# A change to a kernel

A Trainium2 kernel in raw Bass. Each change is traced through the code before it is run; then its result is given, and at the end why.

## The inputs

From the reference program:

~~~python
kernel_name = 'mk_xattn_seq_d4_seqx_r4_6c2546'
~~~

The reference program's inputs, by name, type and shape:

~~~text
x: float32 [16, 128, 256]
ctx_1024: float32 [16, 128, 256]
mask_BxS2_ik1: int32 [16, 128]
mask_1x1xSxS2_fk1: float32 [1, 1, 128, 128]
mask_Bx1x1xS2_fk0: float32 [16, 1, 1, 128]
mask_SxS_bk1: bool [128, 128]
L0_xattn_Wq: float32 [256, 256]
L0_xattn_Wk: float32 [256, 256]
L0_xattn_Wv: float32 [256, 256]
L0_xattn_Wo: float32 [256, 256]
L0_xattn_W1: float32 [256, 1024]
L0_xattn_b1: float32 [1024]
L0_xattn_W2: float32 [1024, 256]
L0_xattn_b2: float32 [256]
L0_xattn_ln1_g: float32 [256]
L0_xattn_ln1_b: float32 [256]
L0_xattn_ln2_g: float32 [256]
L0_xattn_ln2_b: float32 [256]
L1_xattn_ln1_g: float32 [256]
L1_xattn_ln1_b: float32 [256]
L1_xattn_ln2_g: float32 [256]
L1_xattn_ln2_b: float32 [256]
L1_xattn_ln3_g: float32 [256]
L1_xattn_ln3_b: float32 [256]
L1_xattn_a1_wq: float32 [256, 256]
L1_xattn_a1_wk: float32 [256, 256]
L1_xattn_a1_wv: float32 [256, 256]
L1_xattn_a1_wo: float32 [256, 256]
L1_xattn_a1_bo: float32 [256]
L1_xattn_a2_wq: float32 [256, 256]
L1_xattn_a2_wk: float32 [256, 256]
L1_xattn_a2_wv: float32 [256, 256]
L1_xattn_a2_wo: float32 [256, 256]
L1_xattn_a2_bo: float32 [256]
L1_xattn_ff_w1: float32 [256, 2048]
L1_xattn_ff_b1: float32 [2048]
L1_xattn_ff_w2: float32 [1024, 256]
L1_xattn_ff_b2: float32 [256]
L1_xattn_d_q1: float32 [1]
L1_xattn_d_k1: float32 [1]
L1_xattn_d_v1: float32 [1]
L1_xattn_d_w1: float32 [1]
L1_xattn_d_q2: float32 [1]
L1_xattn_d_k2: float32 [1]
L1_xattn_d_v2: float32 [1]
L1_xattn_d_w2: float32 [1]
L2_xattn_mha1_wq: float32 [256, 256]
L2_xattn_mha1_bq: float32 [256]
L2_xattn_mha1_wk: float32 [256, 256]
L2_xattn_mha1_bk: float32 [256]
L2_xattn_mha1_wv: float32 [256, 256]
L2_xattn_mha1_bv: float32 [256]
L2_xattn_mha1_wo: float32 [256, 256]
L2_xattn_mha1_bo: float32 [256]
L2_xattn_mha2_wq: float32 [256, 256]
L2_xattn_mha2_bq: float32 [256]
L2_xattn_mha2_wk: float32 [256, 256]
L2_xattn_mha2_bk: float32 [256]
L2_xattn_mha2_wv: float32 [256, 256]
L2_xattn_mha2_bv: float32 [256]
L2_xattn_mha2_wo: float32 [256, 256]
L2_xattn_mha2_bo: float32 [256]
L2_xattn_ffn_w1: float32 [256, 1024]
L2_xattn_ffn_b1: float32 [1024]
L2_xattn_ffn_w2: float32 [1024, 256]
L2_xattn_ffn_b2: float32 [256]
L2_xattn_ln1_g: float32 [256]
L2_xattn_ln1_b: float32 [256]
L2_xattn_ln2_g: float32 [256]
L2_xattn_ln2_b: float32 [256]
L2_xattn_ln3_g: float32 [256]
L2_xattn_ln3_b: float32 [256]
L3_xattn_ca_qw: float32 [256, 256]
L3_xattn_ca_qb: float32 [256]
L3_xattn_ca_kw: float32 [256, 256]
L3_xattn_ca_kb: float32 [256]
L3_xattn_ca_vw: float32 [256, 256]
L3_xattn_ca_vb: float32 [256]
L3_xattn_ca_ow: float32 [256, 256]
L3_xattn_ca_ob: float32 [256]
L3_xattn_sa_qw: float32 [256, 256]
L3_xattn_sa_qb: float32 [256]
L3_xattn_sa_kw: float32 [256, 256]
L3_xattn_sa_kb: float32 [256]
L3_xattn_sa_vw: float32 [256, 256]
L3_xattn_sa_vb: float32 [256]
L3_xattn_sa_ow: float32 [256, 256]
L3_xattn_sa_ob: float32 [256]
L3_xattn_w1: float32 [256, 1024]
L3_xattn_b1: float32 [1024]
L3_xattn_w2: float32 [1024, 256]
L3_xattn_b2: float32 [256]
L3_xattn_ln1_g: float32 [256]
L3_xattn_ln1_b: float32 [256]
L3_xattn_ln2_g: float32 [256]
L3_xattn_ln2_b: float32 [256]
L3_xattn_ln3_g: float32 [256]
L3_xattn_ln3_b: float32 [256]
~~~

## The kernel

This version passes the check below. Parts that the changes do not touch are left out, as marked.

~~~python
import concourse.bass as bass
from concourse import mybir
from contextlib import ExitStack
FP32 = mybir.dt.float32
BF16 = mybir.dt.bfloat16
ALU = mybir.AluOpType
ACT = mybir.ActivationFunctionType
AX = mybir.AxisListType
B, S, D, H, FF = 16, 128, 256, 16, 1024
DH = D // H
P = 128
C = D // P
G = 2
ST = 2
NG = B // (G * ST)
T = G * S
FC = FF // P
HC = H // C
HU = 4
US = HU * S
UJ = H // HU
U = G * UJ
MAGIC = 12582912.0
STEPS = [
    [("ctx", {}), ("stage", {}), ("tin", {}), ("local", {}), ("out", {"w": "Wo"}),
     ("norm", {"eps": 1e-5}), ("post", {"g": "L0_ln1_g", "b": "L0_ln1_b"}), ("tin", {"g": "L0_ln1_g", "b": "L0_ln1_b"}),
     ("bias", {"v": "L0_b2"}), ("ffn", {"w1": "W1", "b1": "L0_b1", "w2": "W2", "act": "relu"}),
# ... lines 28 to 51 left out
NL = len(STEPS)
def pieces_of(kind, arg):
    if kind == "att":
        return [("k", 1), ("q", 1), ("v", 1)]
    if kind == "local":
        return [("qk", 1), ("lv", 1)]
    if kind == "out":
# ... lines 59 to 65 left out
def events_of(kind, arg):
# ... lines 67 to 73 left out
    if kind == "ffn":
        ev += ["hid"] * (FC if arg["act"] == "geglu" else FC // 2)
    if kind in ("att", "local"):
        ev.append("mix")
    return ev
KINDS = ["ctx", "stage", "norm", "tin", "bias", "local", "att", "qatt", "mix", "out", "ffn", "geglu", "hid", "yadd", "post"]
PER_PASS = {k: [sum(events_of(*s).count(k) for s in layer) for layer in STEPS] for k in KINDS}
PER_PASS["mix_phase"] = [ST * n for n in PER_PASS["mix"]]
PER_PASS["att_phase"] = [ST * n for n in PER_PASS["att"]]
PER_PASS["qatt_phase"] = [ST * n for n in PER_PASS["qatt"]]
PER_PASS["local_phase"] = [ST * n for n in PER_PASS["local"]]
PER_PASS["masked_phase"] = [ST * sum("mask" in arg for _, arg in layer) for layer in STEPS]
FROM_ONE = ("post", "yadd", "tin", "ffn",  "mix_phase", "att_phase", "local_phase")
BEFORE = {k: [(k in FROM_ONE) + NG * sum(PER_PASS[k][:n]) for n in range(NL + 1)] for k in PER_PASS}
def layer_plan(layer):
    n = {k: 0 for k in KINDS}
    plan, chain, spot = [], [], 0
    for kind, arg in STEPS[layer]:
        for piece, spots in pieces_of(kind, arg):
            chain.append((piece, spot, arg, dict(n)))
            spot += spots
        if kind in ("att", "local"):
            plan += [chain, (kind, arg, dict(n))]
            chain, spot = [], 0
# ... lines 98 to 100 left out
PLAN = [layer_plan(layer) for layer in range(NL)]
# ... lines 102 to 117 left out
AFTER = ("norm", "scale")
# ... lines 119 to 133 left out
def layer_weights():
    def dd(names, pre):
        return [(n, pre + n, D, D) for n in names]
    return [
        dd(["Wq", "Wk", "Wv", "Wo"], "L0_xattn_") + [("W1", "L0_xattn_W1", D, FF), ("W2", "L0_xattn_W2", FF, D)],
        dd(["a1_wq", "a1_wk", "a1_wv", "a1_wo", "a2_wq", "a2_wk", "a2_wv", "a2_wo"], "L1_xattn_")
        + [("ff_w1", "L1_xattn_ff_w1", D, 2 * FF), ("ff_w2", "L1_xattn_ff_w2", FF, D)],
        dd(["mha1_wq", "mha1_wk", "mha1_wv", "mha1_wo", "mha2_wq", "mha2_wk", "mha2_wv", "mha2_wo"], "L2_xattn_")
        + [("ffn_w1", "L2_xattn_ffn_w1", D, FF), ("ffn_w2", "L2_xattn_ffn_w2", FF, D)],
        dd(["ca_qw", "ca_kw", "ca_vw", "ca_ow", "sa_qw", "sa_kw", "sa_vw", "sa_ow"], "L3_xattn_")
        + [("w1", "L3_xattn_w1", D, FF), ("w2", "L3_xattn_w2", FF, D)],
    ]
WEIGHTS = layer_weights()
COLUMNS = [("L0_ln1_g", D), ("L0_ln1_b", D), ("L0_b1", FF)] \
# ... lines 148 to 152 left out
ROWS = ["L0_ln1_g", "L0_ln1_b", "L0_b2", "L0_ln2_g", "L0_ln2_b", "L1_a1_bo", "L1_a2_bo", "L1_ff_b2",
        "L2_mha1_bo", "L2_mha1_bv", "L2_ln1_g", "L2_ln1_b", "L2_mha2_bo", "L2_mha2_bv", "L2_ln2_g", "L2_ln2_b",
        "L2_ffn_b2", "L2_ln3_g", "L2_ln3_b", "L3_ca_ob", "L3_ca_vb", "L3_sa_ob", "L3_sa_vb", "L3_b2"]
DELTAS = ["d_q1", "d_k1", "d_v1", "d_w1", "d_q2", "d_k2", "d_v2", "d_w2"]
def program(nc, a, out):
    ctx = ExitStack()
    with ctx:
        def sb(name, shape, dt=FP32):
            return ctx.enter_context(nc.sbuf_tensor(name, shape, dt))
        def two(name, shape, dt=FP32):
            return [sb(f"{name}{st}", shape, dt) for st in range(ST)]
        def sem(name):
            return ctx.enter_context(nc.semaphore(name))
        w_slot = [sb("w_slot0", [P, C * 4 * 2 * D + 2 * C * FF]), sb("w_slot1", [P, C * 8 * D + C * 2 * FF + FC * D])]
        x_all = sb("x_all", [P, B, D])
        xn = two("xn", [P, G, D])
        ctx_in = two("ctx_in", [P, G, D])
        hT = two("hT", [P, C, T])
        cT = two("cT", [P, C, T])
        QT = two("QT", [P, C, T])
        KT = two("KT", [P, C, T])
        V = two("V", [P, G, H, DH + 1])
        O = two("O", [P, G, D])
        OT = two("OT", [P, C, T])
        QKb = two("QKb", [P, 2, C, T], BF16)
        QTb = [b[:, 0] for b in QKb]
        KTb = [b[:, 1] for b in QKb]
        xc = [b[:, :, :, :].rearrange("p a c t -> p (a c t)").bitcast(FP32).rearrange("p (g d) -> p g d", g=G) for b in QKb]
        Vb = two("Vb", [P, G, D], BF16)
        hid = sb("hid", [P, FC, T])
        gate = sb("gate", [P, 2, T])
        NP = 8
        NK = 4
        work = sb("work", [P, (NP + NK + 2) * US + US])
        ident = sb("ident", [P, P])
        ident_b = sb("ident_b", [P, P], BF16)
        own_head = sb("own_head", [P, HC])
        own_head_b = sb("own_head_b", [P, HC], BF16)
        vrows = sb("vrows", [P, P])
        vcols = sb("vcols", [P, P])
        vcols_q = sb("vcols_q", [P, P])
        rows = sb("rows", [P, len(ROWS), D])
        look = sb("look", [P, S])
        pad = sb("pad", [P, B, S])
        drop_in = sb("drop_in", [P, S], mybir.dt.uint8)
        drop = sb("drop", [P, S])
        live = sb("live", [P, 3])
        keep_in = sb("keep_in", [P, B], mybir.dt.int32)
        keep = sb("keep", [P, B])
        deltas = sb("deltas", [P, 8])
        rdeltas = sb("rdeltas", [P, 8])
        score_scale = sb("score_scale", [P, 2])
        out_scale = sb("out_scale", [P, 2])
        neg_half = sb("neg_half", [P, G])
        stats = two("stats", [P, G, 6])
        meanvar = two("meanvar", [P, G, 2])
        vareps = two("vareps", [P, G])
        rstd = two("rstd", [P, G])
        shifts = sb("shifts", [P, U * HU])
        rowsums = sb("rowsums", [P, U * HU])
        rowmax = sb("rowmax", [P, G, H])
        rowsum = sb("rowsum", [P, 2, H])
        rowinv = sb("rowinv", [P, 2, H])
        winv = sb("winv", [P, 2, HU])
        oinv = sb("oinv", [P, G, H])
        prob = [work[:, US * n:US * (n + 1)] for n in range(NP)]
        KB = [work[:, US * (NP + n):US * (NP + 1 + n)] for n in range(NK)]
        PT = [work[:, US * (NP + NK + n):US * (NP + NK + 1 + n)] for n in range(2)]
        probb = [work[:, US * (NP + NK + 2) + US // 2 * n:US * (NP + NK + 2) + US // 2 * (n + 1)].bitcast(BF16) for n in range(2)]
        KBb = [k[:, 0:US // 2].bitcast(BF16) for k in KB]
        PTb = [p[:, 0:US // 2].bitcast(BF16) for p in PT]
        HALF = D * H // 2
        prodA, prodB, prodD = [work[:, HALF * n:HALF * (n + 1)] for n in range(3)]
        E = work[:, 3 * HALF:3 * HALF + G * D].rearrange("p (g d) -> p g d", g=G)
        V0 = [work[:, 3 * HALF + (1 + st) * G * D:3 * HALF + (2 + st) * G * D].rearrange("p (g h d) -> p g h d", g=G, h=H) for st in range(ST)]
        ps = ctx.enter_context(nc.psum_tensor("ps", [P, 8, 512], FP32))
        def bank(n, width=512):
            return ps[:, n, 0:width]
        one, other = bank(6), bank(7)
        once = """keep_loaded keep_ready more_tables vrows_loaded rows_loaded small_loaded x_first x_rest stored waits_passed live_step
            ident_zeroed ident_ready own_set own_half own_ready consts_ready vcols_ps tables_ready
            KB_ready scores_ps masked max_ready shift_ready exp_ready inv_ready winv_ready weighted rounded prob_ready
            PT_ps PT_ready o_ps oinv_ready o_ready
            A_low A_high E_low_ps E_high E_max E_shift E_exp E_sum E_inv E_ready B_low B_high O_high""".split()
        s = {n: sem(n) for n in once}
        per_stream = """ctx_loaded ctx_ps ctx_ready xc_ready xn_ready tin_ps hT_ready stats_ready moments_ready eps_added rstd_ready
            scaled_in post_done bias_done yadd_done y_ps q_ps k_ps v_ps q_ready k_ready v_ready quant_a quant_b
            ot_ps ot_ready hid_ps gate_ps gate_ready hid_ready qk_ps lv_ps locQ_ready locK_ready locV_ready""".split()
        c = [{n: sem(f"{n}{st}") for n in per_stream} for st in range(ST)]
        w_att = [sem(f"w_att{n}") for n in range(NL)]
        w_ffn = [sem(f"w_ffn{n}") for n in range(NL)]
        def use(kind, layer, g, k):
            n = PER_PASS[kind][layer]
            return g * n + (BEFORE[kind][layer] + k)
        def phase(kind, layer, g, mix, st):
            return use(kind + "_phase", layer, g, ST * mix + st)
        def masked_phase(layer, g, mix, st):
            return use("masked_phase", layer, g, (ST * mix if PER_PASS["masked_phase"][layer] > ST else 0) + st)
        weight = []
        for layer in range(NL):
            at, table = 0, {}
            for name, arg, k, n in WEIGHTS[layer]:
                size = k // P * n
                table[name] = w_slot[layer % 2][:, at:at + size].rearrange("p (c n) -> p c n", n=n)
                at += size
            weight.append(table)
        col_at, at = {}, 0
        for name, size in COLUMNS:
            col_at[name] = (at, size // P)
            at += size // P
        n_cols = at
        def col(name, c, table=vcols):
            return table[:, col_at[name][0] + c:col_at[name][0] + c + 1]
        def row(name):
            return rows[:, ROWS.index(name), :]
        def src_of(name):
            return a[name[0:3] + "xattn_" + name[3:]]
        def seq(g, st, j=0):
            return g * (ST * G) + (st * G + j)
        def x_of(g, st, j):
            return x_all[:, bass.ds(seq(g, st, j), 1), :]
        def tok(j):
            return slice(j * S, (j + 1) * S)
        def wait_apart(eng, signal, value):
            eng.wait_ge(signal, value)
            eng.sem_inc(s["waits_passed"], 1)
        def passes(eng, emit_mix, emit_piece, late, before_last=lambda layer: None):
            def chain(layer, g, st, number):
                return [(spot, emit_piece(layer, g, st), piece, arg, n) for piece, spot, arg, n in PLAN[layer][2 * number]]
            def joined(layer, g, after, st):
                return join(layer, after[0], emit_piece(layer, g, st), emit_piece(*after, st))
            def attend(layer, g, st, mix, pieces):
                kind, arg, n = PLAN[layer][2 * mix + 1]
                together(emit_mix(kind, layer, g, st, arg, n, mix), STEPS_OF[kind], pieces, late)
            def one_pass(layer, g, after):
                n_mix = len(PLAN[layer]) // 2
                for m in range(n_mix):
                    if m:
                        attend(layer, g, 0, m, chain(layer, g, 1, m))
                    attend(layer, g, 1, m, joined(layer, g, after, 0) if m == n_mix - 1 and after else chain(layer, g, 0, m + 1))
                if after:
                    attend(*after, 0, 0, joined(layer, g, after, 1))
                else:
                    together(None, 0, chain(layer, g, 1, n_mix), late)
            together(None, 0, chain(0, 0, 0, 0), late)
            attend(0, 0, 0, 0, chain(0, 0, 1, 0))
            for layer in range(NL):
                with eng.Fori(0, NG - 1) as g:
                    one_pass(layer, g, (layer, g + 1))
                before_last(layer)
                one_pass(layer, NG - 1, (layer + 1, 0) if layer + 1 < NL else None)
        N_SMALL = 3 + len(DELTAS)
        block = ctx.enter_context(nc.Block())
        @block.sync
        def _(sp):
            ctx_view = a["ctx_1024"].rearrange("b p d -> p b d")
            x_view = a["x"].rearrange("b p d -> p b d")
            out_view = out.rearrange("b p d -> p b d")
            first = ST * G
            def load_weights(layer, which=None):
                for name, arg, k, n in WEIGHTS[layer]:
                    kind = "att" if n == D and k == D else "ffn"
                    if which not in (None, kind):
                        continue
                    done = w_att[layer] if kind == "att" else w_ffn[layer]
                    sp.dma_start(weight[layer][name], a[arg].rearrange("(c p) n -> p c n", p=P)).then_inc(done, 16)
            def load_ctx(t, g):
                for st in range(ST):
                    sp.wait_ge(c[st]["ctx_ps"], t)
                    sp.dma_start(ctx_in[st][:, :, :], ctx_view[:, bass.ds(seq(g, st), G), :]).then_inc(c[st]["ctx_loaded"], 16)
            sp.dma_start(x_all[:, 0:first, :], x_view[:, 0:first, :]).then_inc(s["x_first"], 16)
            for st in range(ST):
                sp.dma_start(ctx_in[st][:, :, :], ctx_view[:, st * G:(st + 1) * G, :]).then_inc(c[st]["ctx_loaded"], 16)
            sp.dma_start(keep_in[:, :], a["mask_BxS2_ik1"]).then_inc(s["keep_loaded"], 16)
            load_weights(0, "att")
            for name, size in COLUMNS:
                c0, n = col_at[name]
                sp.dma_start(vrows[c0:c0 + n, :], src_of(name).rearrange("(c p) -> c p", p=P)).then_inc(s["vrows_loaded"], 16)
            load_weights(0, "ffn")
            sp.dma_start(x_all[:, first:B, :], x_view[:, first:B, :]).then_inc(s["x_rest"], 16)
            for n, name in enumerate(ROWS):
                sp.dma_start(rows[:, n, :], src_of(name).partition_broadcast(P)).then_inc(s["rows_loaded"], 16)
            for n, d in enumerate(DELTAS):
                sp.dma_start(deltas[:, n:n + 1], a["L1_xattn_" + d].partition_broadcast(P)).then_inc(s["small_loaded"], 16)
            sp.dma_start(look[:, :], a["mask_1x1xSxS2_fk1"][0, 0]).then_inc(s["small_loaded"], 16)
            sp.dma_start(pad[:, :, :], a["mask_Bx1x1xS2_fk0"].rearrange("b x y k -> (x y b) k").partition_broadcast(P))\
                .then_inc(s["small_loaded"], 16)
            sp.dma_start(drop_in[:, :], a["mask_SxS_bk1"]).then_inc(s["small_loaded"], 16)
            load_weights(1)
            for layer in range(NL):
                with sp.Fori(1, NG - 1) as g:
                    load_ctx(g + layer * NG, g)
                if 0 < layer < NL - 1:
                    for st in range(ST):
                        sp.wait_ge(c[st]["yadd_done"], G * BEFORE["yadd"][layer])
                    load_weights(layer + 1)
                load_ctx(NG - 1 + layer * NG, NG - 1)
                if layer + 1 < NL:
                    load_ctx((layer + 1) * NG, 0)
            with sp.Fori(0, NG) as g:
                for st in range(ST):
                    sp.wait_ge(c[st]["yadd_done"], G * use("yadd", NL - 1, g, PER_PASS["yadd"][NL - 1]))
                    sp.dma_start(out_view[:, bass.ds(seq(g, st), G), :], x_all[:, bass.ds(seq(g, st), G), :]).then_inc(s["stored"], 16)
            sp.wait_ge(s["stored"], 16 * NG * ST)
        ATT_LAG = {False: 2, True: 4}
        LATE = 1
        SUM_LAG = 1
        LOCAL_STEPS = {
            "pe": {1: [0], 2: [1]},
            "act": {2: [0], 3: [1]},
            "dve": {0: [("A", 0)], 1: [("A", 1)], 2: [("S", 0)], 3: [("W", 0), ("S", 1), ("B", 0)], 4: [("W", 1), ("B", 1)], 5: [("L", 0)], 6: [("L", 1)]},
            "pool": {0: [("A", 0)], 1: [("A", 1)], 3: [("B", 0)], 4: [("B", 1)]},
        }
        STEPS_OF = {"att": U + ATT_LAG[True] + 1, "local": 7}
        PARTS = 2
        HP = H // PARTS
        def energy_parts(st, j, part):
            hs, x = slice(part * HP, (part + 1) * HP), DH // 2
            prod = prodA[:, part * HP * P:(part + 1) * HP * P].rearrange("p (h x y) -> p h x y", h=HP, x=x)
            qq = QT[st][:, j, :].rearrange("p (h d) -> p h d", h=H)[:, hs, 0:x].unsqueeze(3).broadcast_to([P, HP, x, DH])
            kk = KT[st][:, j, :].rearrange("p (h d) -> p h d", h=H)[:, hs, :].unsqueeze(2).broadcast_to([P, HP, x, DH])
            return prod, qq, kk
        def output_parts(st, j, half):
            x = DH // 2
            prod = (prodD if half else prodB).rearrange("p (x h y) -> p x h y", x=x, h=H)
            e = E[:, j, half * P:(half + 1) * P].rearrange("p (x y) -> p x y", y=DH).unsqueeze(2).broadcast_to([P, x, H, DH])
            v = V0[st][:, j, :, :].unsqueeze(1).broadcast_to([P, x, H, DH])
            return prod, e, v
        @block.tensor
        def _(pe):
            def weights_there(layer, att=True, ffn=True):
                n_att = sum(1 for w in WEIGHTS[layer] if w[2] == D and w[3] == D)
                if att:
                    pe.wait_ge(w_att[layer], 16 * n_att)
                if ffn:
                    pe.wait_ge(w_ffn[layer], 16 * (len(WEIGHTS[layer]) - n_att))
            def product(dst, lhsT, rhs, chunks):
                for k in range(chunks):
                    mm = pe.matmul(dst, lhsT(k), rhs(k), start=(k == 0), stop=(k == chunks - 1))
                return mm
            def emit_piece(layer, g, st):
                q = c[st]
                w = weight[layer]
                def turned(dst, src):
                    for m in range(C):
                        for j in range(G):
                            mm = pe.transpose(dst[:, m * T + j * S:m * T + (j + 1) * S], src[:, j, m * P:(m + 1) * P], ident[:, :])
                    return mm
                def emit(piece, arg, n):
                    if piece == "ctx":
                        pe.wait_ge(q["ctx_loaded"], 16 * (use("ctx", layer, g, 0) + 1))
                        turned(one, ctx_in[st]).then_inc(q["ctx_ps"], 1)
                    elif piece == "tin":
                        pe.wait_ge(q["hid_ready"], FC * use("ffn", layer, g, n["ffn"]))
                        if n["norm"]:
                            pe.wait_ge(q["xn_ready"], G * use("norm", layer, g, n["norm"]))
                            turned(other, xn[st]).then_inc(q["tin_ps"], 1)
                        else:
                            pe.wait_ge(q["xc_ready"], use("stage", layer, g, 0) + 1)
                            turned(other, xc[st]).then_inc(q["tin_ps"], 1)
                    elif piece == "q":
                        pe.wait_ge(q["yadd_done"], G * use("yadd", layer, g, n["yadd"]))
                        for m in range(C):
                            mm = product(one[:, m * T:(m + 1) * T], lambda k: w[arg["w"] % "q"][:, k, m * P:(m + 1) * P],
                                         lambda k: hT[st][:, k, :], C)
                        mm.then_inc(q["q_ps"], 1)
                    elif piece == "k":
                        pe.wait_ge(q["hT_ready"], C * use("tin", layer, g, n["tin"]))
                        pe.wait_ge(q["ctx_ready"], use("ctx", layer, g, 0) + 1)
                        kv = hT[st] if arg["src"] == "self" else cT[st]
                        for m in range(C):
                            mm = product(other[:, m * T:(m + 1) * T], lambda k: w[arg["w"] % "k"][:, k, m * P:(m + 1) * P],
                                         lambda k: kv[:, k, :], C)
                        mm.then_inc(q["k_ps"], 1)
                    elif piece == "v":
                        kv = hT[st] if arg["src"] == "self" else cT[st]
                        pe.wait_ge(q["k_ready"], C * (use("att", layer, g, n["att"]) + 1))
                        for j in range(G):
                            mm = product(other[:, j * D:(j + 1) * D], lambda k: kv[:, k, tok(j)], lambda k: w[arg["w"] % "v"][:, k, :], C)
                        mm.then_inc(q["v_ps"], 1)
                    elif piece == "qk":
                        if isinstance(g, int) and g == 0:
                            weights_there(0, att=st == 0, ffn=st == 1)
                        pe.wait_ge(q["hT_ready"], C * use("tin", layer, g, n["tin"]))
                        pe.wait_ge(q["ctx_ready"], use("ctx", layer, g, 0) + 1)
                        for j in range(G):
                            b = (4, 2)[st] + j
                            product(bank(b)[:, 0:D], lambda k: hT[st][:, k, tok(j)], lambda k: w["Wq"][:, k, :], C)
                            product(bank(b)[:, D:2 * D], lambda k: cT[st][:, k, tok(j)], lambda k: w["Wk"][:, k, :], C)\
                                .then_inc(q["qk_ps"], 1)
                        if isinstance(g, int) and g == 0 and st == 0:
                            pe.wait_ge(s["vrows_loaded"], 16 * len(COLUMNS))
                            pe.transpose(bank(0)[:, 0:n_cols], vrows[0:n_cols, :], ident[0:n_cols, 0:n_cols]).then_inc(s["vcols_ps"], 1)
                    elif piece == "lv":
                        for j in range(G):
                            mm = product(other[:, j * D:(j + 1) * D], lambda k: cT[st][:, k, tok(j)], lambda k: w["Wv"][:, k, :], C)
                        mm.then_inc(q["lv_ps"], 1)
                    elif piece == "ot":
                        if st == 1 and layer == NL - 1 and isinstance(g, int) and n["out"] == PER_PASS["out"][layer] - 1:
                            pe.wait_ge(c[0]["yadd_done"], G * BEFORE["yadd"][NL])
                        pe.wait_ge(s["o_ready"], G * (phase("mix", layer, g, n["mix"] - 1, st) + 1))
                        turned(one, O[st]).then_inc(q["ot_ps"], 1)
                    elif piece == "y":
                        pe.wait_ge(q["ot_ready"], use("out", layer, g, n["out"]) + 1)
                        for j in range(G):
                            mm = product(other[:, j * D:(j + 1) * D], lambda k: OT[st][:, k, tok(j)], lambda k: w[arg["w"]][:, k, :], C)
                        mm.then_inc(q["y_ps"], 1)
                    elif piece[0] == "f":
                        f, w1 = int(piece[1:]), w[arg["w1"]]
                        at = FC * use("ffn", layer, g, n["ffn"])
                        b = one if f % 2 == 0 else other
                        if f == 0:
                            pe.wait_ge(q["hT_ready"], C * use("tin", layer, g, n["tin"]))
                            if layer < NL - 1 or not isinstance(g, int):
                                pe.wait_ge(q["ctx_ready"], use("ctx", layer, g, 0) + 2)
                        if arg["act"] == "geglu":
                            if f >= 2:
                                pe.wait_ge(q["hid_ready"], at + f - 1)
                            product(b[:, 0:T], lambda k: w1[:, k, FF + f * P:FF + (f + 1) * P], lambda k: hT[st][:, k, :], C)
                            product(b[:, T:2 * T], lambda k: w1[:, k, f * P:(f + 1) * P], lambda k: hT[st][:, k, :], C)\
                                .then_inc(q["hid_ps"], 1)
                        else:
                            if f >= 2:
                                pe.wait_ge(q["hid_ready"], at + 2 * (f - 1))
                            for e in range(2):
                                m = 2 * f + e
                                mm = product(b[:, e * T:(e + 1) * T], lambda k: w1[:, k, m * P:(m + 1) * P], lambda k: hT[st][:, k, :], C)
                            mm.then_inc(q["hid_ps"], 1)
                    elif piece == "y2":
                        pe.wait_ge(q["hid_ready"], FC * (use("ffn", layer, g, n["ffn"]) + 1))
                        for j in range(G):
                            mm = product(one[:, j * D:(j + 1) * D], lambda k: hid[:, k, tok(j)], lambda k: w[arg["w2"]][:, k, :], FC)
                        mm.then_inc(q["y_ps"], 1)
                return emit
            def emit_mix(kind, layer, g, st, arg, n, mix):
                q = c[st]
                if kind == "local":
                    lp = phase("local", layer, g, mix, st)
                    def energies(j):
                        for h in range(H):
                            if h % HP == 0:
                                pe.wait_ge(s["A_low"], PARTS * (G * (lp - 1) + j) + h // HP + 1)
                            mm = pe.matmul(bank(j)[:, 0:P], ident[:, :], prodA[:, h * P:(h + 1) * P], start=(h == 0), stop=(h == H - 1))
                        mm.then_inc(s["E_low_ps"], 1)
                    def step(i):
                        if i == 0 and st == 0 and isinstance(g, int) and g == 0:
                            pe.wait_ge(s["tables_ready"], 1)
                        if i == 0:
                            pe.wait_ge(q["locV_ready"], use("local", layer, g, 0) + 1)
                            pe.wait_ge(q["yadd_done"], G * use("yadd", layer, g, 0))
                        for j in LOCAL_STEPS["pe"].get(i, ()):
                            energies(j)
                    return step
                quant = "quant" in arg
                ap = phase("att", layer, g, mix, st)
                mp = phase("mix", layer, g, mix, st)
                q_at, k_at = (QTb[st], KBb) if quant else (QT[st], KB)
                eye, width = (ident_b, DH) if quant else (ident, DH + 1)
                lag = ATT_LAG[quant]
                def scores(u):
                    j, m = u // UJ, u % UJ // 2
                    if u == 0:
                        att = use("att", layer, g, n["att"])
                        pe.wait_ge(q["q_ready"], C * (att + 1))
                        pe.wait_ge(q["k_ready"], C * (att + 1))
                    if u == 1:
                        pe.wait_ge(q["v_ready"], G * (use("att", layer, g, n["att"]) + 1))
                    pe.wait_ge(s["KB_ready"], U * ap + u + 1)
                    if u >= 2 and "mask" in arg:
                        pe.wait_ge(s["masked"], U * masked_phase(layer, g, mix, st) + u - 1)
                    else:
                        pe.wait_ge(s["exp_ready"], U * ap + u - 1)
                    pe.matmul(bank(u % 2), q_at[:, m, tok(j)], k_at[u % NK], start=True, stop=True).then_inc(s["scores_ps"], 1)
                def turn(u):
                    if quant:
                        pe.wait_ge(s["prob_ready"], U * phase("qatt", layer, g, mix, st) + u + 1)
                    else:
                        pe.wait_ge(s["exp_ready"], U * ap + u + 1)
                    pe.wait_ge(s["PT_ready"], U * ap + u - 1)
                    for h in range(HU):
                        if quant:
                            mm = pe.transpose(bank(2 + u % 2).bitcast(BF16)[:, tok(h)], probb[u % 2][:, tok(h)], eye[:, :])
                        else:
                            mm = pe.transpose(bank(2 + u % 2)[:, tok(h)], prob[u % NP][:, tok(h)], eye[:, :])
                    mm.then_inc(s["PT_ps"], 1)
                def values(u):
                    j = u // UJ
                    pe.wait_ge(s["PT_ready"], U * ap + u + 1)
                    if u % UJ == 0:
                        pe.wait_ge(s["o_ready"], G * (mp - 1) + j + 1)
                    for h in range(HU):
                        hh = u % UJ * HU + h
                        rhs = Vb[st][:, j, hh * DH:(hh + 1) * DH] if quant else V[st][:, j, hh, :]
                        mm = pe.matmul(bank(4 + j)[:, hh * width:(hh + 1) * width], (PTb if quant else PT)[u % 2][:, tok(h)], rhs,
                                       start=True, stop=True)
                    mm.then_inc(s["o_ps"], 1)
                def step(i):
                    if i < U:
                        scores(i)
                    if 0 <= i - lag < U:
                        turn(i - lag)
                    if 0 <= i - lag - 1 < U:
                        values(i - lag - 1)
                return step
            pe.wait_ge(s["ident_ready"], 2)
            passes(pe, emit_mix, emit_piece, 0,
                   before_last=lambda layer: weights_there(layer + 1) if layer + 1 < NL else None)
        @block.scalar
        def _(act):
            def emit_piece(layer, g, st):
                q = c[st]
                def emit(piece, arg, n):
                    if piece == "ctx":
                        act.wait_ge(q["ctx_ps"], use("ctx", layer, g, 0) + 1)
# ... lines 567 to 594 left out
                    elif piece == "qk":
                        if isinstance(g, int) and g == 0:
                            act.wait_ge(s["keep_ready" if st == 0 else "tables_ready"], 1)
                        for j in range(G):
                            b = bank((4, 2)[st] + j)
                            act.wait_ge(q["qk_ps"], G * use("local", layer, g, 0) + j + 1)
                            act.activation(KT[st][:, j, :], b[:, D:2 * D], ACT.Copy, scale=keep[:, bass.ds(seq(g, st, j), 1)])\
                                .then_inc(q["locK_ready"], 1)
                            act.activation(QT[st][:, j, :], b[:, 0:D], ACT.Copy).then_inc(q["locQ_ready"], 1)
                    elif piece == "lv":
                        act.wait_ge(q["lv_ps"], use("local", layer, g, 0) + 1)
                        act.activation(V0[st], other.rearrange("p (g h d) -> p g h d", g=G, h=H), ACT.Copy).then_inc(q["locV_ready"], 1)
                    elif piece == "ot":
# ... lines 608 to 626 left out
            def emit_mix(kind, layer, g, st, arg, n, mix):
                if kind == "local":
                    lp = phase("local", layer, g, mix, st)
                    def step(i):
                        for j in LOCAL_STEPS["act"].get(i, ()):
                            act.wait_ge(s["E_shift"], G * (lp - 1) + j + 1)
                            act.activation(E[:, j, :], E[:, j, :], ACT.Exp).then_inc(s["E_exp"], 1)
                    return step
                quant = "quant" in arg
                ap = phase("att", layer, g, mix, st)
                lag = ATT_LAG[quant]
                def step(i):
                    u = i - lag
# ... lines 640 to 662 left out
        def _(dve):
            def emit_piece(layer, g, st):
                q = c[st]
                def quantise(dst, scratch, src, delta, at, done, count):
                    dve.tensor_scalar(scratch, src, rdeltas[:, delta:delta + 1], -128.0, ALU.mult, ALU.max).then_inc(q["quant_a"], 1)
                    dve.wait_ge(q["quant_a"], at + 1)
                    dve.tensor_scalar(scratch, scratch, 127.0, MAGIC, ALU.min, ALU.add).then_inc(q["quant_b"], 1)
                    dve.wait_ge(q["quant_b"], at + 1)
                    dve.tensor_scalar(dst, scratch, MAGIC, None, ALU.subtract).then_inc(done, count)
# ... lines 672 to 727 left out
            def local_mix(layer, g, st, mix):
                q = c[st]
                lp = phase("local", layer, g, mix, st)
                kl = use("local", layer, g, 0)
                def energies(j):
                    dve.wait_ge(q["locK_ready"], G * kl + j + 1)
                    dve.wait_ge(q["locQ_ready"], G * kl + j + 1)
                    if j == 1:
                        dve.wait_ge(s["E_high"], G * (lp - 1) + j)
                    qq = QT[st][:, j, :].rearrange("p (h d) -> p d h", h=H)[:, DH // 2:DH, :].unsqueeze(2)\
                        .broadcast_to([P, DH // 2, DH, H])
                    kk = KT[st][:, j, :].rearrange("p (h d) -> p d h", h=H).unsqueeze(1).broadcast_to([P, DH // 2, DH, H])
                    dve.tensor_tensor(prodD.rearrange("p (x y h) -> p x y h", x=DH // 2, y=DH), qq, kk, ALU.mult).then_inc(s["A_high"], 1)
                    dve.wait_ge(s["A_high"], G * (lp - 1) + j + 1)
                    dve.wait_ge(s["o_ready"], G * (lp - 1) + j + 1)
                    dve.tensor_reduce(E[:, j, P:2 * P], prodD.rearrange("p (e h) -> p e h", h=H), AX.X, ALU.add).then_inc(s["E_high"], 1)
                def softmax(j):
                    x = DH // 2
                    e = E[:, j, :].rearrange("p (x y) -> p x y", x=DH)
                    low_ps = bank(j)[:, 0:P].rearrange("p (x y) -> p x y", x=x)
                    dve.wait_ge(s["E_high"], G * (lp - 1) + j + 1)
                    dve.tensor_reduce(rowmax[:, j, x:DH], e[:, x:DH, :], AX.X, ALU.max).then_inc(s["E_max"], 1)
                    dve.wait_ge(s["E_low_ps"], G * lp + j + 1)
                    dve.tensor_reduce(rowmax[:, j, 0:x], low_ps, AX.X, ALU.max).then_inc(s["E_max"], 1)
                    dve.wait_ge(s["E_max"], 2 * (G * (lp - 1) + j + 1))
                    dve.tensor_tensor(e[:, x:DH, :], e[:, x:DH, :], rowmax[:, j, x:DH].unsqueeze(2).broadcast_to([P, x, DH]), ALU.subtract)
                    dve.tensor_tensor(e[:, 0:x, :], low_ps, rowmax[:, j, 0:x].unsqueeze(2).broadcast_to([P, x, DH]), ALU.subtract)\
                        .then_inc(s["E_shift"], 1)
                def weights(j):
                    e = E[:, j, :].rearrange("p (x y) -> p x y", x=DH)
                    dve.wait_ge(s["E_exp"], G * (lp - 1) + j + 1)
                    dve.tensor_reduce(rowsum[:, j, :], e, AX.X, ALU.add).then_inc(s["E_sum"], 1)
                    dve.wait_ge(s["E_sum"], G * (lp - 1) + j + 1)
                    dve.reciprocal(rowinv[:, j, :], rowsum[:, j, :]).then_inc(s["E_inv"], 1)
                    dve.wait_ge(s["E_inv"], G * (lp - 1) + j + 1)
                    dve.tensor_tensor(e, e, rowinv[:, j, :].unsqueeze(2).broadcast_to([P, DH, DH]), ALU.mult)\
                        .then_inc(s["E_ready"], 1)
                def outputs(j):
                    dve.wait_ge(s["E_ready"], G * (lp - 1) + j + 1)
                    dve.wait_ge(q["locV_ready"], kl + 1)
                    if j == 0:
                        dve.wait_ge(s["E_high"], G * lp)
                    else:
                        dve.wait_ge(s["O_high"], G * (lp - 1) + j)
                    dve.tensor_tensor(*output_parts(st, j, 1), ALU.mult).then_inc(s["B_high"], 1)
                    dve.wait_ge(s["B_high"], G * (lp - 1) + j + 1)
                    dve.tensor_reduce(O[st][:, j, P:2 * P], prodD.rearrange("p (e y) -> p e y", y=DH), AX.X, ALU.add).then_inc(s["O_high"], 1)
                def low_outputs(j):
                    dve.wait_ge(s["B_low"], G * (lp - 1) + j + 1)
                    dve.wait_ge(s["O_high"], G * (lp - 1) + j + 1)
                    dve.tensor_reduce(O[st][:, j, 0:P], prodB.rearrange("p (e y) -> p e y", y=DH), AX.X, ALU.add).then_inc(s["o_ready"], 1)
                def step(i):
                    for f, j in LOCAL_STEPS["dve"].get(i, ()):
                        {"A": energies, "S": softmax, "W": weights, "B": outputs, "L": low_outputs}[f](j)
                return step
            def emit_mix(kind, layer, g, st, arg, n, mix):
                if kind == "local":
                    return local_mix(layer, g, st, mix)
                quant, masked = "quant" in arg, "mask" in arg
                ap = phase("att", layer, g, mix, st)
                lag = ATT_LAG[quant]
                qp = phase("qatt", layer, g, mix, st) if quant else None
                if masked:
                    vp = masked_phase(layer, g, mix, st)
                def shift(u):
# ... lines 793 to 806 left out
                    if not quant:
                        dve.tensor_reduce(shift_u, sc, AX.X, ALU.max, negate=True).then_inc(s["shift_ready"], 1)
                        return
                    dve.tensor_reduce(shift_u, sc, AX.X, ALU.max, negate=True).then_inc(s["max_ready"], 1)
                    dve.wait_ge(s["max_ready"], U * qp + u + 1)
                    scale = score_scale[:, arg["quant"]:arg["quant"] + 1]
                    dve.tensor_scalar(shift_u, shift_u, scale, None, ALU.mult).then_inc(s["shift_ready"], 1)
                def sums(u):
                    dw = 4 * arg["quant"] + 3
                    dve.wait_ge(s["exp_ready"], U * ap + u + 1)
                    dve.reciprocal(rowinv[:, u % 2, 0:HU], rowsums[:, u * HU:(u + 1) * HU]).then_inc(s["inv_ready"], 1)
                    dve.wait_ge(s["inv_ready"], U * qp + u + 1)
                    if u >= 2:
                        dve.wait_ge(s["weighted"], U * qp + u - 1)
                    dve.tensor_scalar(winv[:, u % 2, :], rowinv[:, u % 2, 0:HU], rdeltas[:, dw:dw + 1], None, ALU.mult)\
                        .then_inc(s["winv_ready"], 1)
                def round_weights(u):
                    dve.wait_ge(s["weighted"], U * qp + u + 1)
                    dve.tensor_scalar(prob[u % NP], prob[u % NP], 255.0, MAGIC, ALU.min, ALU.add).then_inc(s["rounded"], 1)
# ... lines 826 to 876 left out
            def before_last(layer):
                if layer == 0:
                    tables()
                    dve.wait_ge(s["rows_loaded"], 16 * len(ROWS))
                    dve.wait_ge(s["consts_ready"], ST)
# ... lines 882 to 888 left out
        def _(pool):
# ... lines 890 to 918 left out
            def emit_mix(kind, layer, g, st, arg, n, mix):
                q = c[st]
                if kind == "local":
                    lp = phase("local", layer, g, mix, st)
                    kl = use("local", layer, g, 0)
                    def energies(j):
                        pool.wait_ge(q["locK_ready"], G * kl + j + 1)
                        pool.wait_ge(q["locQ_ready"], G * kl + j + 1)
                        pool.wait_ge(s["E_low_ps"], G * lp + j)
                        for part in range(PARTS):
                            pool.tensor_tensor(*energy_parts(st, j, part), ALU.mult).then_inc(s["A_low"], 1)
                    def outputs(j):
                        pool.wait_ge(s["E_ready"], G * (lp - 1) + j + 1)
                        pool.wait_ge(q["locV_ready"], kl + 1)
                        pool.wait_ge(s["o_ready"], G * lp + j)
                        pool.tensor_tensor(*output_parts(st, j, 0), ALU.mult).then_inc(s["B_low"], 1)
                    def step(i):
                        for f, j in LOCAL_STEPS["pool"].get(i, ()):
                            (energies if f == "A" else outputs)(j)
# ... lines 938 to 941 left out
                def spread(u):
                    j, m, half = u // UJ, u % UJ // 2, u % 2
                    if u == 0 and layer == 1 and mix == 0 and st == 0 and isinstance(g, int):
                        pool.wait_ge(s["o_ready"], G * phase("mix", layer, g, mix, st))
                    if u == 0:
                        pool.wait_ge(q["k_ready"], C * (use("att", layer, g, n["att"]) + 1))
                    pool.wait_ge(s["scores_ps"], U * ap + u + 1 - NK)
                    keys = (KTb if quant else KT)[st][:, m, tok(j)].unsqueeze(1).broadcast_to([P, HU, S])
                    pool.tensor_tensor((KBb if quant else KB)[u % NK].rearrange("p (h k) -> p h k", h=HU), keys,
                                       own[:, half * HU:(half + 1) * HU].unsqueeze(2).broadcast_to([P, HU, S]), ALU.mult)\
                        .then_inc(s["KB_ready"], 1)
                def weigh(u):
                    pr = prob[u % NP].rearrange("p (h k) -> p h k", h=HU)
                    pool.wait_ge(s["winv_ready"], U * phase("qatt", layer, g, mix, st) + u + 1)
                    pool.tensor_tensor(pr, pr, winv[:, u % 2, :].unsqueeze(2).broadcast_to([P, HU, S]), ALU.mult).then_inc(s["weighted"], 1)
                def step(i):
                    for u in (range(2 + 1) if i == 0 else range(i + 2, min(i + 2 + 1, U))):
                        spread(u)
                    if quant and 0 <= i - SUM_LAG < U:
                        weigh(i - SUM_LAG)
# ... lines 962 to 992 left out
INS = ["x", "ctx_1024", "mask_BxS2_ik1", "mask_1x1xSxS2_fk1", "mask_Bx1x1xS2_fk0", "mask_SxS_bk1"] \
    + [w[1] for layer in WEIGHTS for w in layer] \
    + sorted({n[0:3] + "xattn_" + n[3:] for n in [c[0] for c in COLUMNS] + ROWS}) + ["L1_xattn_" + d for d in DELTAS]
def kernel(**inputs):
# ... lines 997 to 1001 left out
    for name in INS:
# ... lines 1003 to 1007 left out
        args[name] = nc.dram_tensor(f"in_{name}", v.shape, mybir.dt.from_np(v.dtype), kind="ExternalInput").ap()
    out = nc.dram_tensor("out", (B, S, D), FP32, kind="ExternalOutput").ap()
# ... lines 1010 to 1013 left out
~~~

## The check

Each version is built for the chip and then run in the instruction-level simulator with its race detector on. The run must end, and the outputs must be finite and agree with the reference within bounds. A version can fail by a data race, a semaphore race, a deadlock, NaN or inf, wrong values, a read of memory that it has not written, or a refusal by the build. The simulator fills memory that was never written with NaN and refuses most reads of bytes that still belong to an earlier tile. The race detector takes semaphore waits and drains, with what follows from them, as order. Queue order serves between TensorE's matmuls and transposes, except in the row-tile case below; on another engine it does not order a compute instruction's write after an earlier compute instruction's read, whatever the distance. It also counts as data races, when nothing orders them, two engines on one PSUM bank and 32-partition quadrant, reads included; two matmuls from different row tiles of one tiling mode into one bank and quadrant; and two Pool instructions in which different Q7 cores both read or both write the same 16 partitions, the cores being counted from each operand's start partition. A wait on an engine's compute instruction covers its earlier compute instructions. Most reads of SBUF or PSUM bytes last written under another tensor's name are refused, padding included.

## Change 1, to the kernel above

~~~diff
--- before.py
+++ after.py
@@ -358,12 +358,12 @@
         LATE = 1
         SUM_LAG = 1
         LOCAL_STEPS = {
-            "pe": {1: [0], 2: [1]},
-            "act": {2: [0], 3: [1]},
-            "dve": {0: [("A", 0)], 1: [("A", 1)], 2: [("S", 0)], 3: [("W", 0), ("S", 1), ("B", 0)], 4: [("W", 1), ("B", 1)], 5: [("L", 0)], 6: [("L", 1)]},
-            "pool": {0: [("A", 0)], 1: [("A", 1)], 3: [("B", 0)], 4: [("B", 1)]},
+            "pe": {2: [0], 4: [1]},
+            "act": {3: [0], 5: [1]},
+            "dve": {0: [("A", 0)], 2: [("S", 0)], 3: [("W", 0), ("B", 0)], 4: [("A", 1)], 5: [("S", 1)], 6: [("W", 1), ("L", 0)], 7: [("B", 1)], 8: [("L", 1)]},
+            "pool": {0: [("A", 0)], 1: [("A", 1)], 4: [("B", 0)], 7: [("B", 1)]},
         }
-        STEPS_OF = {"att": U + ATT_LAG[True] + 1, "local": 7}
+        STEPS_OF = {"att": U + ATT_LAG[True] + 1, "local": 9}
         PARTS = 2
         HP = H // PARTS
         def energy_parts(st, j, part):
~~~

### Trace

1. The diff, in order.
   - `"pe"`: `energies(0)` moves from step 1 to 2 and `energies(1)` from 2 to 4. It touches banks 0 and 1, `prodA`, `A_low` and `E_low_ps`.
   - `"act"`: the Exp on `E[:, 0]` moves from 2 to 3 and on `E[:, 1]` from 3 to 5 (`E_shift`, `E_exp`).
   - `"dve"`: the order becomes A0, S0, W0, B0, A1, S1, W1, L0, B1, L1. It was A0, A1, S0, W0, S1, B0, W1, B1, L0, L1. It touches `prodD`, `E`, `O`, `E_high`, `O_high` and `o_ready`.
   - `"pool"`: A0 and A1 stay, B0 moves from 3 to 4 and B1 from 4 to 7 (`prodA`, `prodB`, `A_low`, `B_low`).
   - `STEPS_OF["local"]`: 7 becomes 9. No buffer or shape changes.

2. Step count. The largest index used is 8, for L1. With 9 steps, indices 0 to 8 exist if the mix runs that many. `together` is left out, so the interleaving with chain pieces is not guessed at. This closes as far as the printed lines go.

3. PE against Pool. Pool `energies(1)` waits `E_low_ps >= G * lp + 1`. In the first phase lp = 1, because `local_phase` is in `FROM_ONE`, so the value is 3. PE `energies(0)` first waits `A_low >= PARTS * (G * (lp - 1) + j) + h // HP + 1`, which is 1 and then 2. Pool A0 supplies both. DVE `softmax(0)` waits for `E_low_ps >= G * lp + j + 1` = 3 as well, so this counter starts two ahead and PE's first increment reaches 3. Pool A1 can then overwrite `prodA`, its readers having finished. No cycle arises here.

4. ScalarE. Exp(0) waits `E_shift >= 1`, raised by S0 at DVE step 2. W0 at DVE step 3 waits `E_exp >= 1`. Each signal has a producer that does not need a later DVE item, so A0, S0 and W0 complete.

5. DVE by hand, lp = 1, G = 2.
   - A0: the product goes into `prodD`, and the reduce does `.then_inc(s["E_high"], 1)`, so E_high = 1.
   - S0: `wait_ge(s["E_high"], G * (lp - 1) + j + 1)` needs 1 and is met.
   - W0: E_sum, E_inv and E_ready each go to 1.
   - B0, `outputs(0)`: E_ready >= 1 is met. `locV_ready` comes from the lv piece on ScalarE. Then comes `if j == 0: dve.wait_ge(s["E_high"], G * lp)`, which needs 2.
   - Question: who supplies the second increment? The only printed increment of `E_high` is in DVE `energies`, once per j. `energies(1)` is now at step 4, behind this wait on the same engine. In the old order A1 ran at step 1, before B0.

6. Could `E_high` have a head start from an unseen line, as `E_low_ps` has? The unchanged uses imply not. `energies(1)` waits `G * (lp - 1) + j` = 1 to order its `prodD` write after reduce 0, and `softmax(0)` waits 1 to order its read of `E` after that reduce. With a base of 1 both waits would pass before reduce 0 completed, and the Trainium skill's VectorE page says that the DRAIN does not make a same-engine read-after-write safe. These waits need a base of zero to do their work. E_high therefore stands at 1 when B0 asks for 2.

7. Could `together` place step 4 ahead of step 3? Its lines are left out. `step(i)` issues its listed items in list order, and the index is also the pipeline time of the other engines, so ascending order is what the printed tables presuppose. Within that order DVE never reaches A1. The Trainium skill's PSUM page describes the VectorE queue as strict FIFO, so a later instruction cannot pass the blocked one.

8. Middle and last trips. For lp = 2, B0 would need 4 with 3 present, and every later phase has the same gap of one. None of them is reached, since the very first local mix (layer 0, g 0, st 0) stops.

9. Remaining place: `prodD`. If B0 did pass, its reduce would read `prodD` and raise `O_high`, and A1 would then write `prodD` after waiting only for `locK_ready`, `locQ_ready` and E_high >= 1. None of these covers B0's reduce. That would be a write after a read with no order, but it lies behind the blocked wait.

10. Remaining waits. Pool B1 needs `o_ready >= G * lp + 1`, raised by L0 at DVE step 6, ahead of Pool step 7. DVE B1 needs O_high >= 1 from B0. L1 needs B_low >= 2 and O_high >= 2. These would chain correctly if reached.

11. Weighing. The wait of B0 on `E_high` = 2 is unmet on every schedule and comes in the first local phase. The `prodD` overwrite comes later in the queue and is never issued. The forecast is a hang: DVE blocks in `outputs(0)`, and PE, ScalarE, Pool and the output DMAs stall behind it.

Verdict before the run: it deadlocks (chance of passing: 2 in 100).

### Result

The version deadlocked.

~~~text
DeadlockException: Deadlock detected!
simulate(): machine quiescent with 9 timeline(s) still parked — deadlock:
  Core 0: DVE waits for an instruction of its own.
  The program has branches, so an instruction said to be still to come may never run.
  Core 0: DVE is stuck at I-8608 (TensorTensor, kernel.py:772): E_high (Sem138) is 1 and must be >= 2. DVE I-8617 (TensorReduce, kernel.py:743) would add 1, but comes 5 instructions after this wait, on the same engine; 6 more instructions would add to it.
  Core 0: SP is stuck at I-14499 (FusedRegOps, just before kernel.py:322): ctx_ps0 (Sem149) is 1 and must be >= 2. PE I-487 (Matmult, kernel.py:399) would add 1, but comes 32 instructions after I-14514, where PE is stuck; 6 more instructions would add to it.
  Core 0: PE is stuck at I-14514 (FusedRegOps, just before kernel.py:399): locV_ready1 (Sem217) is 0 and must be >= 1. ACT I-5894 (Activation, kernel.py:606) would add 1, but comes 1 instruction after I-5892, where ACT is stuck; 1 more instruction would add to it.
  Core 0: ACT is stuck at I-5892 (Activation, kernel.py:633): E_shift (Sem140) is 1 and must be >= 2. DVE I-8624 (TensorTensor, kernel.py:754) would add 1, but comes 9 instructions after I-8608, where DVE is stuck; 6 more instructions would add to it.
  Core 0: PL is stuck at I-12806 (Ev
~~~

## Trying a fix

Step 5 found this fault: at kernel.py:772 DVE's own wait has `E_high` at 1, needing 2; the adding reduce sits behind it, at kernel.py:743. `outputs(0)` must accept reduce 0's count, and `energies(1)` must wait for `O_high`, closing step 9's `prodD` overwrite while keeping the order.

~~~diff
--- before.py
+++ after.py
@@ -734,5 +734,5 @@
                     dve.wait_ge(q["locQ_ready"], G * kl + j + 1)
                     if j == 1:
-                        dve.wait_ge(s["E_high"], G * (lp - 1) + j)
+                        dve.wait_ge(s["O_high"], G * (lp - 1) + j)
                     qq = QT[st][:, j, :].rearrange("p (h d) -> p d h", h=H)[:, DH // 2:DH, :].unsqueeze(2)\
                         .broadcast_to([P, DH // 2, DH, H])
@@ -767,5 +767,5 @@
                     dve.wait_ge(q["locV_ready"], kl + 1)
                     if j == 0:
-                        dve.wait_ge(s["E_high"], G * lp)
+                        dve.wait_ge(s["E_high"], G * (lp - 1) + j + 1)
                     else:
                         dve.wait_ge(s["O_high"], G * (lp - 1) + j)
~~~

B0 now needs `E_high` 1, which A0 supplies. A1 needs `O_high` 1 from B0, already ahead in the queue, so its write follows that read of `prodD`. S1 waits for `E_high` 2 before B1 reuses the buffer, and L1 waits for both `O_high` counts before the next phase. The new risk is the left-out `together`: PE, ScalarE and Pool items moved against chain pieces, and a cross-engine cycle could have been hidden. That leaves a moderate doubt. Chance of passing: 79 in 100.

The patched version passed the check.

The run confirms that every phase now completes with the new order and with `prodD` ordered; the patched version was not run on a chip. It cures the fault and keeps the whole new table. The new wait in `outputs(0)` repeats one that `softmax(0)` already passed, so it adds no order. `energies(1)` must follow B0's reduce, which the shared `prodD` requires. Neither hunk was run alone, and no other printed place needs mending.

## Why change 1 failed

A wait cannot be met by a later instruction of its own engine. This rule comes from the code and the message. The Trainium skill calls VectorE's queue strict FIFO and lists unsatisfiable semaphore waits among the causes of hangs, so a chip would hang too (not run).

Before the change, A1 at step 1 supplied the second `E_high` increment ahead of B0. There the wait for both, which S1 had already passed earlier in step 3 as `E_high` 2, ordered the write of `outputs(0)` to `prodD` after the read by A1's reduce.

The trace in hindsight. The forecast was right, and step 5 decided it. The base of zero in step 6 was inferred from other waits, and the message's value settles it. Step 7 presumed ascending steps from the left-out `together`; the message confirms it for these two items. Step 2 also left `together` open, and the patched version's pass with 9 steps closes that. Step 3's start of `E_low_ps` at two rests on lines left out; the failing run reached `E_shift` 1, which agrees with it.

Step 9's overwrite was never reached in the failing version. The patched version was given a wait on `O_high` for it before any run could show it, so the hazard was not seen in a run. Step 10's later waits were reached in the patched version, and they chain as the step said.

To carry over. When a static step table is reordered, list each engine's items in the new order and check that every wait whose increments come from that same engine has enough of them ahead of it, especially a wait for a whole phase such as `G * lp` placed in the item for `j == 0`. Then check that each reuse of a shared buffer still waits for the reader that now comes before it.
